# A change to a kernel

A Trainium2 kernel in raw Bass. Each change is traced through the code before it is run; then its result is given, and at the end why.

## The inputs

The reference program's inputs, by name, type and shape:

~~~text
L0_attn_inputs_embeds: float32 [8, 256, 128]
L0_attn_Wqkv: float32 [12, 384, 128]
L0_attn_bqkv: float32 [12, 384]
L0_attn_Wproj: float32 [12, 128, 128]
L0_attn_bproj: float32 [12, 128]
L0_ffn_q_w: float32 [128, 128]
L0_ffn_k_w: float32 [128, 128]
L0_ffn_v_w: float32 [128, 128]
L0_ffn_out_w: float32 [128, 128]
L0_ffn_gate_w: float32 [128, 128]
L0_ffn_gate_b: float32 [128]
L0_ffn_scale_w: float32 [16, 8]
L0_ffn_n1_g: float32 [128]
L0_ffn_n1_b: float32 [128]
L0_ffn_n2_g: float32 [128]
L0_ffn_n2_b: float32 [128]
L0_ffn_moe_gate_w: float32 [128, 8]
L0_ffn_moe_gate_b: float32 [8]
L0_ffn_w1: float32 [8, 128, 256]
L0_ffn_b1: float32 [8, 256]
L0_ffn_ln_g: float32 [8, 256]
L0_ffn_ln_b: float32 [8, 256]
L0_ffn_w2: float32 [8, 256, 128]
L0_ffn_b2: float32 [8, 128]
L0_ffn_res_scale: float32 [8]
~~~

## The kernel

This version passes the check below. Parts that the changes do not touch are left out, as marked.

~~~python
import numpy as np
import concourse.bass as bass
from concourse import mybir
from concourse.alu_op_type import AluOpType as ALU
from contextlib import ExitStack
fp32 = mybir.dt.float32
bf16 = mybir.dt.bfloat16
u32 = mybir.dt.uint32
ACT = mybir.ActivationFunctionType
AX = mybir.AxisListType
P = 128
B, T, C = 8, 256, 128
TT = T // P
NT = B * TT
L = 12
H = 16
HD = C // H
E, F = 8, 256
FC = F // P
GB = 4
Q4 = 4
# ... lines 22 to 27 stand in the diff
WCOLS = CQB
BQ = C + B
def build(nc, x_d, lw_d, lb_d, fw, consts, out_d):
    ctx = ExitStack()
    with ctx:
        def sb(name, shape, dt=fp32):
            return ctx.enter_context(nc.sbuf_tensor(name, shape, dt))
        def sem(name):
            return ctx.enter_context(nc.semaphore(name))
        X = sb("X", [P, B, TT, C])
# ... lines 38 to 44 left out
        IDN = sb("IDN", [P, P])
# ... lines 46 to 72 left out
        VT = sb("VT", [P, NT + TT, H, HD])
        VS = sb("VS", [P, NSLOT, TT, H, QW])
        PT = sb("PT", [P, 4, 2, T])
        STK = sb("STK", [P, 2, NSLOT, H, T], bf16)
        QS, KS = STK[:, 0], STK[:, 1]
        TH = sb("TH", [P, NT, P])
        X2 = sb("X2", [P, NT, C])
# ... lines 80 to 82 left out
        RC = sb("RC", [P, 2, H])
# ... lines 84 to 88 left out
        ROWS = sb("ROWS", [P, 4, C])
        MG = sb("MG", [P, E])
        ER = sb("ER", [P, 3, E])
        NH = sb("NH", [P, NT])
        ST = sb("ST", [P, NT, 6])
        MV = sb("MV", [P, NT, 2])
        VE = sb("VE", [P, NT])
# ... lines 96 to 105 stand in the diff
        B1F = TH[0:3].rearrange("p n c -> p (n c)")
        B2F = X2[0:3, 0:E].rearrange("p n c -> p (n c)")
        B1P = sb("B1P", [P, E * F], bf16)
# ... lines 109 to 128 stand in the diff
        def batches(ap):
            return ap.rearrange("p (b c) -> p b c", b=GB)
        s_const = sem("const_loaded")
        s_x = sem("x_loaded")
        s_w = [sem(f"layer_weights_loaded_{u}") for u in range(2)]
        s_zero = sem("pool_constants_set")
# ... lines 135 to 170 left out
        s_mv = sem("mean_variance_ready")
        s_ve = sem("variance_plus_eps_ready")
        s_rs = sem("rstd_ready")
# ... lines 174 to 189 left out
        s_stk = [sem(f"stack_loaded_{u}") for u in range(NSLOT)]
# ... lines 191 to 201 left out
        s_vs = sem("batch_values_ready")
# ... lines 203 to 218 left out
        s_xn = sem("x2_normalised")
        s_xg = sem("x2_scaled")
        s_x2 = sem("x2_ready")
        s_x2t = sem("x2_transposed")
        s_x2c = sem("x2t_copied")
        s_lg = sem("logits_done")
# ... lines 225 to 247 stand in the diff
        XN = X[:].rearrange("p b t c -> p (b t) c")
        cols = lambda i: slice(4 * P * i, 4 * P * (i + 1))
        flat = lambda ap: ap.rearrange("p a c -> p (a c)")
        XTF = XT[:].rearrange("p b t -> p (b t)")
        SROW = 3 * QW
        KEXP, KMAX = SROW + 3, 2 * QW + HD
        @block.sync
        def _(sp):
            sp.dma_start(AVG[:], consts["avg"]).then_inc(s_const, 16)
            for i in range(4):
                sp.dma_start(X[:, 2 * i:2 * i + 2], x_d[2 * i:2 * i + 2].rearrange("b (p t) c -> p b t c", t=TT)).then_inc(s_x, 16)
            sp.dma_start(IDN[:], consts["ident"]).then_inc(s_const, 16)
            sp.dma_start(MASK[:], consts["mask"]).then_inc(s_const, 16)
            sp.dma_start(DIAG[:], consts["diag"]).then_inc(s_const, 16)
            sp.dma_start(B1F, fw["b1"].broadcast_to([3, E * F])).then_inc(s_eb, 16)
            sp.dma_start(ALF[:], consts["alf"]).then_inc(s_eb, 16)
            sp.dma_start(B2F, fw["b2"].broadcast_to([3, E * C])).then_inc(s_ebp, 16)
# ... lines 265 to 270 stand in the diff
                    sp.dma_start(WL[:, u, 0:WCOLS], lw_d[bass.ds(2 * i + u + 2, 1)].rearrange("l p c -> p (l c)")).then_inc(s_w[u], 16)
                    sp.dma_start(BR[:, u, :], lb_d[bass.ds(2 * i + u + 2, 1), :].broadcast_to([B, 2 * C])).then_inc(s_w[u], 16)
            for n, w in QW_.items():
                sp.dma_start(w[:], fw[n]).then_inc(s_wf, 16)
            sp.dma_start(SWC[:], fw["swc"]).then_inc(s_wf, 16)
            sp.dma_start(EM[:], consts["em"]).then_inc(s_wf, 16)
            sp.dma_start(GBH[:, 0:1], fw["gb"]).then_inc(s_we, 16)
            sp.dma_start(ROWS[:], fw["rows"].broadcast_to([P, 4 * C]).rearrange("p (r c) -> p r c", r=4)).then_inc(s_we, 16)
            sp.dma_start(ER[:], fw["er"].broadcast_to([P, 3 * E]).rearrange("p (r c) -> p r c", r=3)).then_inc(s_we, 16)
            sp.dma_start(MG[:], fw["mg"]).then_inc(s_we, 16)
            sp.dma_start(W1[:], fw["w1"]).then_inc(s_we, 16)
            sp.dma_start(W2[:], fw["w2"]).then_inc(s_we, 16)
            sp.dma_start(LNW[:], fw["lnw"]).then_inc(s_we, 16)
# ... lines 284 to 292 left out
            def load_stack(n, slot):
# ... lines 294 to 296 left out
                row = 0
                for part, times in ((0, 3), (1, 2), (2, 1)):
                    for _ in range(times):
                        sp.dma_start(QS[HD * row:HD * (row + 1), slot], q[part]).then_inc(s_stk[slot], 16)
                        row += 1
                row = 0
                for parts in (3, 2, 1):
                    sp.dma_start(KS[HD * row:HD * (row + parts), slot], k[0:HD * parts]).then_inc(s_stk[slot], 16)
# ... lines 305 to 317 left out
            def sp_step(i, c, last):
                b = NSLOT * i + c
                if not last and c > 0:
                    sp.wait_ge(s_qk, 16 * b)
                    load_stack(b + 2, (c + 2) % NSLOT)
                if not last:
                    for half in range(2):
                        load_shift(b + 1, (c + 1) % NSLOT, half)
            sp_step(0, 0, False)
# ... lines 327 to 332 stand in the diff
                             ACC[:, 4 * i:4 * i + 4].rearrange("p (b t) c -> p b t c", t=TT)).then_inc(s_out, 16)
            sp.wait_ge(s_out, 64)
# ... lines 335 to 340 stand in the diff
            nc.gpsimd.tensor_copy(RT[:], IDN[:].unsqueeze(1).broadcast_to([P, B, C])).then_inc(s_zero, 1)
            nc.gpsimd.tensor_copy(IA[:, 1], IDN[:].unsqueeze(1).broadcast_to([P, B, C])).then_inc(s_zero, 1)
            with pool.Fori(0, L) as l:
                pool.wait_ge(s_kv, l + 1)
                nc.gpsimd.tensor_tensor(V8[0:B], KV[0:B, C:].unsqueeze(1).broadcast_to([B, B, C]),
# ... lines 346 to 357 stand in the diff
                t = slice(4 * i, 4 * i + 4)
                pool.wait_ge(s_mv, i + 1)
                nc.gpsimd.tensor_scalar(VE[:, t], MV[:, t, 1], EPS, None, ALU.add).then_inc(s_ve, 1)
                pool.wait_ge(s_ve, i + 1)
                nc.gpsimd.tensor_tensor(RS[:, t], VE[:, t], NH[:, t], ALU.pow).then_inc(s_rs, 1)
            for i in range(4):
                rstd(i)
            for i in range(4):
                k, c = flat(KF)[:, cols(i)], cols(i)
                pool.wait_ge(s_k1, i + 1)
                nc.gpsimd.tensor_tensor(k, k, KP[:, 0, c], ALU.subtract).then_inc(s_k1r, 1)
            for i in range(4):
                k, c = flat(KF)[:, cols(i)], cols(i)
                pool.wait_ge(s_k2, i + 1)
                nc.gpsimd.tensor_tensor(KP[:, 2, c], k, KP[:, 1, c], ALU.subtract).then_inc(s_k3, 1)
            def batch_values(b, slot):
                nc.gpsimd.tensor_copy(VS[:, slot, :, :, 0:HD], VT[:, bass.ds(b * TT, TT)]).then_inc(s_vs, 1)
            def shift_parts(n, half, first=False):
# ... lines 376 to 379 left out
                else:
                    pool.wait_ge(s_vs, NSLOT)
                nc.gpsimd.tensor_copy(SH[:, half, 1], SHF[:, half]).then_inc(s_shc, 1)
                pool.wait_ge(s_shc, m + 1)
                nc.gpsimd.tensor_tensor(SH[:, half, 2], SHF[:, half], SH[:, half, 1], ALU.subtract).then_inc(s_shd, 1)
# ... lines 385 to 389 left out
            def pool_step(i, c):
                b = NSLOT * i + c
                if c > 0:
                    pool.wait_ge(s_pv, 8 * b)
                    alone(pool, s_shd, 2 * b + 2)
                    batch_values(b + 2, (c + 2) % NSLOT)
                    pool.wait_ge(s_vs, b + 3)
# ... lines 397 to 399 left out
            with pool.Fori(0, 2) as i:
                for u in range(3):
                    pool_step(i, 1 + u)
            for i in range(4):
                pool.wait_ge(s_shd, 16)
                t = slice(4 * i, 4 * i + 4)
                pool.wait_ge(s_mv, i + 5)
# ... lines 407 to 437 stand in the diff
            pe.wait_ge(s_const, 64)
            pe.wait_ge(s_x, 64)
            for g in range(2):
                for t in range(TT):
                    last = mm(batches(bank(g, 0)), AVG[:], X[:, GB * g:GB * (g + 1), t, :], start=t == 0, stop=t == TT - 1)
                last.then_inc(s_mrow, 1)
            for b in range(B):
                for t in range(TT):
                    last = mm(bank(0, 1)[:, b:b + 1], X[:, b, t, :], AVG[:, 0:1], start=t == 0, stop=t == TT - 1)
# ... lines 447 to 459 left out
            pe.wait_ge(s_zero, 5)
            with pe.Fori(0, L // 2) as i:
                for u in range(2):
# ... lines 463 to 471 left out
                    mm(bank(0, 3)[0:B, 0:2 * C], MEAN[:], W[:, CKT:CKT + 2 * C], start=True, stop=True).then_inc(s_row, 1)
                    mm(bank(1, 3)[:, 0:B], W[:, CQT:CQT + C], MEAN[:], start=True, stop=True).then_inc(s_qbd, 1)
                    pe.wait_ge(s_v8, l + 1)
                    for g in range(2):
                        pe.wait_ge(s_pc, 2 * l + g + 1)
                        for q in range(Q4):
                            quad = slice(QW * q, QW * (q + 1))
# ... lines 479 to 641 left out
            for i in range(4):
                pe.wait_ge(s_otc, i + 1)
                mm(PS[:, 4 + i, :], QW_["gw"][:], flat(OT)[:, cols(i)], start=True, stop=True).then_inc(s_gt, 1)
            for i in range(4):
                pe.wait_ge(s_og, i + 1)
                for k in range(4):
                    last = mm(PS[:, i, k * P:(k + 1) * P], OT[:, 4 * i + k, :], QW_["ow"][:], start=True, stop=True)
                last.then_inc(s_at, 1)
            for i in range(4):
                pe.wait_ge(s_x2, i + 1)
                for k in range(4):
                    last = nc.tensor.transpose(PS[:, 4 + i, k * P:(k + 1) * P], X2[:, 4 * i + k, :], IDN[:])
                last.then_inc(s_x2t, 1)
            pe.wait_ge(s_we, 16 * 7)
            for i in range(4):
                pe.wait_ge(s_x2c, i + 1)
                for k in range(4):
# ... lines 659 to 699 stand in the diff
            for i, (g, k) in enumerate(((0, 3), (1, 3), (0, 0), (1, 0))):
                act.wait_ge(s_xct, i + 1)
                copy(XT[:, 2 * i:2 * i + 2, :], bank(g, k).rearrange("p (b t) -> p b t", b=2)).then_inc(s_xt, 1)
            act.wait_ge(s_zero, 5)
            nc.scalar.copy(MSUM[:, 0:1], IDN[:, 0:1]).then_inc(s_rt, 1)
            nc.scalar.copy(MSUM[:, 1:2], IDN[:, 0:1]).then_inc(s_rt, 1)
            with act.Fori(0, L) as l:
                for g in range(2):
                    act.wait_ge(s_p, 2 * l + g + 1)
                    copy(GV[:, GB * g:GB * (g + 1), :], batches(bank(g, 0))).then_inc(s_pc, 1)
                for g in range(2):
                    act.wait_ge(s_r, 2 * l + g + 1)
                    copy(RT[:, GB * g:GB * (g + 1), :], batches(bank(g, 3))).then_inc(s_rt, 1)
# ... lines 713 to 716 left out
                for g in range(2):
                    act.wait_ge(s_u, 2 * l + g + 1)
                    copy(U[:, GB * g:GB * (g + 1), :], batches(bank(g, 3))).then_inc(s_uc, 1)
# ... lines 720 to 727 left out
            for i in range(4):
                act.wait_ge(s_x1t, i + 1)
                copy(XTF[:, cols(i)], PS[:, i, :]).then_inc(s_xtc, 1)
            for i in range(4):
                act.wait_ge(s_kd, i + 1)
                nc.scalar.activation(flat(KF)[:, cols(i)], PS[:, i, :], ACT.Copy, scale=SCALE).then_inc(s_kf, 1)
            for i in range(4):
                act.wait_ge(s_kf, i + 1)
                copy(KP[:, 0, cols(i)], flat(KF)[:, cols(i)]).then_inc(s_k1, 1)
                act.wait_ge(s_z, i + 1)
                nc.scalar.activation(flat(TH[:])[:, cols(i)], PS[:, 4 + i, :], ACT.Tanh, scale=0.5).then_inc(s_th, 1)
            for i in range(4):
                act.wait_ge(s_qs, i + 1)
                copy(QP[:, 0, cols(i)], flat(QF)[:, cols(i)]).then_inc(s_q1, 1)
                act.wait_ge(s_k1r, i + 1)
                copy(KP[:, 1, cols(i)], flat(KF)[:, cols(i)]).then_inc(s_k2, 1)
            for i in range(4):
                act.wait_ge(s_q1r, i + 1)
                copy(QP[:, 1, cols(i)], flat(QF)[:, cols(i)]).then_inc(s_q2, 1)
            def copy_out(b, g, slot):
                act.wait_ge(s_pv, 8 * b + 2 * g + 2)
                copy(OTS[:, slot, g, :], PS[:, 6, 0:T]).then_inc(s_ot, 1)
# ... lines 750 to 767 left out
            copy_out(7, 3, 7 % NSLOT)
            for i in range(4):
                act.wait_ge(s_ott, i + 1)
                copy(flat(OT)[:, cols(i)], PS[:, i, :]).then_inc(s_otc, 1)
            act.wait_ge(s_gbh, 1)
            for i in range(4):
                act.wait_ge(s_gt, i + 1)
                nc.scalar.activation(flat(TH[:])[:, cols(i)], PS[:, 4 + i, :], ACT.Tanh, scale=0.5, bias=GBH[:, 1:2]).then_inc(s_tg, 1)
            for i in range(4):
                act.wait_ge(s_x2t, i + 1)
# ... lines 778 to 800 stand in the diff
            nc.vector.memset(ONE3[:], 0.0).then_inc(s_eb, 1)
            nc.vector.memset(B1P[:].bitcast(u32), 0).then_inc(s_eb, 1)
            dve.wait_ge(s_eb, 34)
            nc.vector.memset(ONE3[0:3, :], 1.0).then_inc(s_eb, 1)
            dve.wait_ge(s_ebp, 17)
            for full, parts, done, k in ((B1F, B1P, s_eb, 35), (B2F, B2P, s_ebp, 17)):
                nc.vector.tensor_copy(parts[0:3], full).then_inc(done, 1)
                dve.wait_ge(done, k + 1)
                nc.vector.scalar_tensor_tensor(full, parts[0:3], ALF[:, 0:1], full, ALU.mult, ALU.add).then_inc(done, 1)
# ... lines 810 to 812 left out
                nc.vector.scalar_tensor_tensor(full, parts[0:3], ALF[:, 1:2], full, ALU.mult, ALU.add).then_inc(done, 1)
                dve.wait_ge(done, k + 4)
                nc.vector.tensor_copy(parts[0:3], full).then_inc(done, 1)
            for g in range(2):
                dve.wait_ge(s_mrow, g + 1)
                for t in range(TT):
# ... lines 819 to 821 left out
                    tt(xg, xg, batches(bank(g, 0)), ALU.subtract).then_inc(s_xc, 1)
            nc.vector.tensor_copy(MEAN[:], bank(0, 1)[:, 0:B]).then_inc(s_mean, 1)
            nc.vector.tensor_copy(MEAN0[:], bank(0, 1)[:, 0:B]).then_inc(s_zero, 1)
# ... lines 825 to 827 left out
            dve.wait_ge(s_zero, 5)
            with dve.Fori(0, L // 2) as i:
                for u in range(2):
                    l = 2 * i + u
                    dve.wait_ge(s_row, l + 1)
                    tt(KV[0:B, :], bank(0, 3)[0:B, 0:2 * C], BR[:, u, :], ALU.add).then_inc(s_kv, 1)
                    dve.wait_ge(s_qbd, l + 1)
                    nc.vector.tensor_scalar(WL[:, u, CQB:CQB + B], bank(1, 3)[:, 0:B], WL[:, u, CBQ:CBQ + 1], None, ALU.add).then_inc(s_qb, 1)
# ... lines 836 to 842 left out
                    for g in range(2):
                        dve.wait_ge(s_a, 2 * l + g + 1)
                        tt(IA[:, u, GB * g:GB * (g + 1), :], batches(bank(g, 2)),
                           IDN[:].unsqueeze(1).broadcast_to([P, GB, C]), ALU.add).then_inc(s_ia, 1)
# ... lines 847 to 854 left out
            for g in range(2):
                dve.wait_ge(s_r, 2 * L + g + 1)
                tt(IR[:, GB * g:GB * (g + 1), :], batches(bank(g, 3)),
                   IDN[:].unsqueeze(1).broadcast_to([P, GB, C]), ALU.add).then_inc(s_ir, 1)
            dve.wait_ge(s_mean, L + 1)
            tt(MSUM[:], MEAN[:], MEAN0[:], ALU.add).then_inc(s_ms, 1)
# ... lines 861 to 869 left out
            def statistics(src, i, k0):
                for k in range(4):
                    o = nc.vector.bn_stats(ST[:, 4 * i + k, :], src(k))
                o.then_inc(s_st, 1)
                dve.wait_ge(s_st, k0 + i + 1)
                for k in range(4):
                    o = nc.vector.bn_aggr(MV[:, 4 * i + k, :], ST[:, 4 * i + k, :])
                o.then_inc(s_mv, 1)
# ... lines 878 to 896 left out
            for i in range(4):
                q = flat(QF)[:, cols(i)]
                dve.wait_ge(s_q1, i + 1)
                tt(q, q, QP[:, 0, cols(i)], ALU.subtract).then_inc(s_q1r, 1)
            for i in range(4):
                dve.wait_ge(s_q2, i + 1)
                tt(QP[:, 2, cols(i)], flat(QF)[:, cols(i)], QP[:, 1, cols(i)], ALU.subtract).then_inc(s_q3, 1)
# ... lines 904 to 909 left out
            def shift_part(n, half, first=False):
# ... lines 911 to 916 left out
                tt(SHF[:, half], PS[0:H, 7, 0:P], SH[:, half, 0], ALU.subtract).then_inc(s_shb, 1)
            def normalise(b, qt):
                dve.wait_ge(s_tr, 2 * b + qt + 1)
                o = PS[:, 7, :].rearrange("p (h d) -> p h d", d=QW)
                nc.vector.reciprocal(RC[:, qt, :], o[:, :, HD]).then_inc(s_rc, 1)
                dve.wait_ge(s_rc, 2 * b + qt + 1)
                tt(ON[:, bass.ds(2 * b + qt, 1), :].rearrange("p o (h d) -> p (o h) d", d=HD), o[:, :, 0:HD],
                   RC[:, qt, :].unsqueeze(2).broadcast_to([P, H, HD]), ALU.mult).then_inc(s_on, 1)
# ... lines 925 to 952 left out
            nc.vector.tensor_scalar(GBH[:, 1:2], GBH[:, 0:1], 0.5, None, ALU.mult).then_inc(s_gbh, 1)
            for i in range(4):
                dve.wait_ge(s_tg, i + 1)
                o = flat(OT)[:, cols(i)]
                nc.vector.scalar_tensor_tensor(o, flat(TH[:])[:, cols(i)], 1.0, o, ALU.add, ALU.mult).then_inc(s_og, 1)
            quad = lambda ap, i: ap[:, 4 * i:4 * i + 4, :]
            row = lambda r: ROWS[:, r, :].unsqueeze(1).broadcast_to([P, 4, C])
            for i in range(4):
                dve.wait_ge(s_at, i + 1)
                nc.vector.scalar_tensor_tensor(quad(X2, i), PS[:, i, :].rearrange("p (k c) -> p k c", k=4), 0.5, quad(XN, i),
# ... lines 963 to 978 stand in the diff
                ins.then_inc(s_rch, 1)
                dve.wait_ge(s_rch, chain[0])
            per = lambda a: a[:].unsqueeze(2).broadcast_to([P, NT, E])
            each = lambda r: ER[:, r, :].unsqueeze(1).broadcast_to([P, NT, E])
            lg, t8, l2 = (a[:] for a in RT8)
            top1, key1, top2, key2, diff, expd = R1
            red = lambda out, in_, op=ALU.max: nc.vector.tensor_reduce(out[:], in_, AX.X, op)
            dve.wait_ge(s_lg, 1)
            link(tt(lg, PS[:, 0, 0:NT * E].rearrange("p (n e) -> p n e", n=NT), each(0), ALU.add))
            link(red(top1, lg))
            link(tt(t8, lg, per(top1), ALU.is_equal))
            link(tt(t8, t8, each(2), ALU.mult))
            link(red(key1, t8))
            link(tt(t8, each(2), per(key1), ALU.is_equal))
            link(nc.vector.scalar_tensor_tensor(l2, t8, -3.0e38, lg, ALU.mult, ALU.add))
            link(red(top2, l2))
            link(tt(t8, l2, per(top2), ALU.is_equal))
            link(tt(t8, t8, each(2), ALU.mult))
# ... lines 997 to 1064 stand in the diff
        q = i // QW
        a = (i % QW) // HD * HD
        mask[i, q, a:a + HD] = SCALE
# ... lines 1068 to 1073 stand in the diff
    Wq, Wk, Wv = Wqkv[:, :C], Wqkv[:, C:2 * C], Wqkv[:, 2 * C:]
    lw = np.ascontiguousarray(np.concatenate([bqkv[:, :C, None], bproj[:, :, None], t(Wk), t(Wv), t(Wq), t(Wproj), Wq], axis=2))
    return lw, np.ascontiguousarray(bqkv[:, C:])
def kernel(**inputs):
    import concourse.bacc as bacc
    from concourse.bass_utils import run_bass_kernel_spmd
    a = {k.replace("L0_", ""): np.asarray(v) for k, v in inputs.items()}
    lw, lb = layer_pack(a["attn_Wqkv"], a["attn_bqkv"], a["attn_Wproj"], a["attn_bproj"])
    order = list(range(1, E)) + [0]
    col = lambda v: np.ascontiguousarray(v.reshape(-1, 1))
    by_unit = lambda v: v[order].reshape(E, FC, P).transpose(2, 1, 0)
    index = np.arange(E, 0, -1).astype(np.float32)
# ... lines 1086 to 1103 left out
~~~

## The check

Each version is built for the chip and then run in the instruction-level simulator with its race detector on. The run must end, and the outputs must be finite and agree with the reference within bounds. A version can fail by a data race, a semaphore race, a deadlock, NaN or inf, wrong values, a read of memory that it has not written, or a refusal by the build. The simulator fills memory that was never written with NaN and refuses most reads of bytes that still belong to an earlier tile.

## Change 1, to the kernel above

~~~diff
--- before.py
+++ after.py
@@ -22,6 +22,8 @@
 QW = P // Q4
 EPS = 1e-5
 SCALE = float(np.float32(1.0) / np.sqrt(np.float32(HD)))
+NS = (NT * P + (E - 1) * (P - 1)) // P
+NX = NS + 2
 NSLOT = 3
 CBQ, CBP, CKT, CVT, CQT, CPT, CQN = 0, 1, 2, 2 + C, 2 + 2 * C, 2 + 3 * C, 2 + 4 * C
 CQB = CQN + C
@@ -96,10 +98,17 @@
         RS = sb("RS", [P, NT])
         OT = QF
         late = STK[:].rearrange("p a b c d -> p (a b c d)").bitcast(fp32)
-        HN = late[:, 0:2048].rearrange("p (u k f) -> p u k f", u=2, k=4)
-        GT = late[:, 2048:4096].rearrange("p (u c t) -> p u c t", u=2, c=FC)
-        ACC = late[:, 4096:6144].rearrange("p (n c) -> p n c", n=NT)
-        X2T = late[:, 6144:8192]
+        la = [0]
+        def late_piece(n):
+            la[0] += n
+            return late[:, la[0] - n:la[0]]
+        X2T = late_piece(NT * P)
+        ACC = late_piece(NT * C).rearrange("p (n c) -> p n c", n=NT)
+        XS = late_piece(4 * C).rearrange("p (u k c) -> p u k c", u=2, k=2)
+        YS = late_piece(4 * C).rearrange("p (u k c) -> p u k c", u=2, k=2)
+        XST = late_piece(4 * P).rearrange("p (u t) -> p u t", u=2)
+        HN = late_piece(4 * F).rearrange("p (u k f) -> p u k f", u=2, k=2)
+        GT = late_piece(4 * F).rearrange("p (u c t) -> p u c t", u=2, c=FC)
         W1 = sb("W1", [P, E, F])
         W2 = sb("W2", [P, E, FC, C])
         LNW = sb("LNW", [P, 2, FC, E])
@@ -109,20 +118,39 @@
         B2P = sb("B2P", [P, E * C], bf16)
         ONE3 = sb("ONE3", [P, P], bf16)
         ALF = sb("ALF", [3, 2])
-        ST2 = sb("ST2", [P, 2, 4, 6])
-        MV2 = sb("MV2", [P, 2, 4, 2])
-        VE2 = sb("VE2", [P, 2, 4])
-        NG2 = sb("NG2", [P, 2, 4])
-        RS2 = sb("RS2", [P, 2, 4])
-        NB2 = sb("NB2", [P, 2, 4])
-        MK = sb("MK", [P, NT])
-        RT8 = [sb(f"RT8_{n}", [P, NT, E]) for n in range(3)]
-        OH = sb("OH", [P, NT, E])
+        ST2 = sb("ST2", [P, 2, 2, 6])
+        MV2 = sb("MV2", [P, 2, 2, 2])
+        VE2 = sb("VE2", [P, 2, 2])
+        RS2 = sb("RS2", [P, 2, 2])
+        NB = sb("NB", [P, NT])
+        vals = VT[:].rearrange("p n h d -> p (n h d)")
+        va = [0]
+        def value_piece(n, a, b):
+            va[0] += n
+            return vals[:, va[0] - n:va[0]].rearrange("p (a b) -> p a b", a=a)
+        RT8 = [value_piece(NT * E, NT, E) for n in range(3)]
+        OH = value_piece((NT + 1) * E, NT + 1, E)
+        BASE = value_piece(NT * E, NT, E)
+        UNIT = value_piece(P * 2, 2, P)
+        SC_ = value_piece(E * NT + E * E + NX, 1, E * NT + E * E + NX)[:, 0]
+        FULL = value_piece(E * NT, E, NT)
+        BEFORE = value_piece(E * E, E, E)
+        LATER = value_piece(NX * (E - 2), NX, E - 2)
+        TILES = SC_[:, 0:E * NT].rearrange("p (e k) -> p e k", e=E)
+        LOWER = SC_[:, E * NT:E * NT + E * E].rearrange("p (e d) -> p e d", e=E)
+        TILE = SC_[:, E * NT + E * E:]
+        NTILE, START = sb("NTILE", [P, E]), sb("START", [P, E])
+        SLOT, TEXP = sb("SLOT", [P, NT]), sb("TEXP", [P, NX])
+        SLOTI = sb("SLOTI", [P, NT], u32)
+        TEXPI = sb("TEXPI", [P, NX], u32)
         R1 = [sb(f"R1_{n}", [P, NT]) for n in range(6)]
         RSC = sb("RSC", [P, NT])
         WS = sb("WS", [P, NT])
+        SW = sb("SW", [P, NT])
         PS = ctx.enter_context(nc.psum_tensor("PS", [P, 8, 512], fp32))
         scr = nc.dram_tensor("parts", (2, H, 3, HD, (NT + TT) * P), bf16).ap()
+        xs_d = nc.dram_tensor("sorted_x2", (NS * P, C), fp32).ap()
+        ys_d = nc.dram_tensor("sorted_outputs", (NS * P, C), fp32).ap()
         scm = nc.dram_tensor("shifts", (NSLOT, 3, H, T), bf16).ap()
         def bank(g, k):
             return PS[:, 4 * g + k, :]
@@ -225,23 +253,40 @@
         s_rch = sem("routing_steps")
         s_ed = sem("second_weight_exponential")
         s_oh = sem("routing_ready")
-        s_acc = sem("expert_output_cleared")
+        s_zf = sem("sorted_rows_cleared")
+        s_vsz = sem("values_cleared")
+        s_sc = sem("slot_constants_loaded")
+        s_rk = sem("ranks_done")
+        s_slot = sem("slots_ready")
+        s_te = sem("tile_experts_ready")
+        s_sct = sem("x2_scattered")
+        s_xs = [sem(f"sorted_x2_loaded_{u}") for u in range(2)]
+        s_xst = sem("sorted_x2_transposed")
+        s_xsc = sem("sorted_x2t_copied")
         s_h1 = sem("hidden_done")
         s_st2 = sem("hidden_statistics_taken")
         s_mv2 = sem("hidden_mean_variance")
         s_ve2 = sem("hidden_variance_plus_eps")
-        s_rs2a = sem("hidden_rstd")
-        s_rs2 = sem("hidden_rstd_and_shift")
+        s_rs2 = sem("hidden_rstd")
         s_nrm = sem("hidden_normalised")
         s_td = sem("hidden_transposed")
         s_gl = sem("gelu_ready")
         s_y = sem("expert_output_done")
-        s_sel = sem("expert_output_selected")
-        s_mk = sem("expert_mask_ready")
+        s_yc = sem("expert_output_copied")
+        s_ys = [sem(f"sorted_outputs_stored_{u}") for u in range(2)]
+        s_got = [sem(f"outputs_gathered_{u}") for u in range(4)]
+        s_nb = sem("shift_ready")
+        s_wx = sem("weighted_x2_ready")
         s_xb = sem("x1_plus_bias_ready")
-        s_f1, s_f2, s_f3, s_f4, s_f5 = (sem(f"final_{n}") for n in ("scaled", "weighted", "normalised", "gained", "summed"))
+        s_f1, s_f2, s_f3 = (sem(f"final_{n}") for n in ("weighted", "centred", "summed"))
         s_fo = sem("output_rows_ready")
         block = ctx.enter_context(nc.Block())
+        NPAIR = NS // 2
+        assert NS % 2 == 0 and NPAIR % 2 == 1
+        def tile_experts(engine, first, n):
+            return nc.values_load_multi_w_load_instructions(
+                TEXPI[0:1, bass.ds(first, n)], engines=(engine,), min_val=0, max_val=E - 2,
+                skip_runtime_bounds_check_because="it counts E - 2 comparisons")[1]
         def alone(engine, semaphore, value):
             engine.wait_ge(semaphore, value)
             engine.nop(nofuse=True)
@@ -265,6 +310,8 @@
             for u in range(2):
                 sp.dma_start(WL[:, u, 0:WCOLS], lw_d[u]).then_inc(s_w[u], 16)
                 sp.dma_start(BR[:, u, :], lb_d[u:u + 1, :].broadcast_to([B, 2 * C])).then_inc(s_w[u], 16)
+            sp.wait_ge(s_vsz, 1)
+            sp.dma_start(xs_d.rearrange("(p n) c -> p (n c)", p=P), VS[:].rearrange("p a b c d -> p (a b c d)")[:, 0:NS * C]).then_inc(s_zf, 16)
             with sp.Fori(0, L // 2 - 1) as i:
                 for u in range(2):
                     sp.wait_ge(s_mean, 2 * i + u + 2)
@@ -327,6 +374,27 @@
             with sp.Fori(0, 2) as i:
                 for u in range(3):
                     sp_step(i, 1 + u, False)
+            sp.wait_ge(s_vs, NSLOT + 6)
+            sp.dma_start(UNIT, consts["unit"].rearrange("p (a b) -> p a b", a=2)).then_inc(s_sc, 16)
+            sp.dma_start(SC_, consts["slots"].broadcast_to([P, E * NT + E * E + NX])).then_inc(s_sc, 16)
+            sp.wait_ge(s_sct, 16 * NT)
+            def load_sorted(m, u):
+                if not isinstance(m, int) or m > 1:
+                    sp.wait_ge(s_xst, m + 1 - 2)
+                sp.dma_start(XS[:, u], xs_d[bass.ds(2 * m * P, 2 * P)].rearrange("(k p) c -> p k c", k=2)).then_inc(s_xs[u], 16)
+            def store_outputs(m, u):
+                sp.wait_ge(s_yc, m + 1)
+                sp.dma_start(ys_d[bass.ds(2 * m * P, 2 * P)].rearrange("(k p) c -> p k c", k=2), YS[:, u]).then_inc(s_ys[u], 16)
+            for m in range(4):
+                load_sorted(m, m % 2)
+            with sp.Fori(0, NPAIR // 2 - 2) as i:
+                for u in range(2):
+                    load_sorted(2 * i + u + 4, u)
+                    store_outputs(2 * i + u, u)
+            for m in range(NPAIR - 5, NPAIR):
+                if m + 4 < NPAIR:
+                    load_sorted(m + 4, m % 2)
+                store_outputs(m, m % 2)
             for i in range(4):
                 sp.wait_ge(s_fo, i + 1)
                 sp.dma_start(out_d[2 * i:2 * i + 2].rearrange("b (p t) c -> p b t c", t=TT),
@@ -335,6 +403,7 @@
         @block.gpsimd
         def _(pool):
             nc.gpsimd.memset(B2P[:], 0.0).then_inc(s_ebp, 1)
+            nc.gpsimd.memset(VS[:], 0.0).then_inc(s_vsz, 1)
             nc.gpsimd.memset(KV[:], 0.0).then_inc(s_zero, 1)
             nc.gpsimd.memset(V8[:], 0.0).then_inc(s_zero, 1)
             pool.wait_ge(s_const, 64)
@@ -346,12 +415,11 @@
                                         DIAG[:].unsqueeze(2).broadcast_to([B, B, C]), ALU.mult).then_inc(s_v8, 1)
             nc.gpsimd.memset(NH[:], -0.5).then_inc(s_stk0, 1)
             nc.gpsimd.memset(VT[:, NT:], 0.0).then_inc(s_stk0, 1)
-            nc.gpsimd.memset(VS[:], 0.0).then_inc(s_zero, 1)
+            pool.wait_ge(s_zf, 16)
+            nc.gpsimd.memset(VS[:, :, :, :, HD:HD + 1], 1.0).then_inc(s_zero, 1)
             pool.wait_ge(s_zero, 6)
-            nc.gpsimd.memset(VS[:, :, :, :, HD:HD + 1], 1.0).then_inc(s_zero, 1)
+            nc.gpsimd.memset(STK[:].bitcast(u32), 0).then_inc(s_zero, 1)
             pool.wait_ge(s_zero, 7)
-            nc.gpsimd.memset(STK[:].bitcast(u32), 0).then_inc(s_zero, 1)
-            pool.wait_ge(s_zero, 8)
             nc.gpsimd.memset(KS[SROW:SROW + 3], 1.0).then_inc(s_stk0, 1)
             pool.wait_ge(s_stk0, 3)
             def rstd(i):
@@ -407,31 +475,45 @@
                 nc.gpsimd.tensor_scalar(VE[:, t], MV[:, t, 1], EPS, None, ALU.add).then_inc(s_ve, 1)
                 pool.wait_ge(s_ve, i + 5)
                 nc.gpsimd.tensor_tensor(RS[:, t], VE[:, t], NH[:, t], ALU.pow).then_inc(s_rs, 1)
-            nc.gpsimd.memset(ACC, 0.0).then_inc(s_acc, 1)
             nc.gpsimd.tensor_tensor(XN, XN, ROWS[:, 3, :].unsqueeze(1).broadcast_to([P, NT, C]), ALU.add).then_inc(s_xb, 1)
-            def hidden_rstd(n, u):
-                alone(pool, s_mv2, n + 1)
-                nc.gpsimd.tensor_scalar(NG2[:, u], MV2[:, u, :, 0], -1.0, None, ALU.mult).then_inc(s_ve2, 1)
+            pool.wait_ge(s_slot, 1)
+            for n in range(NT):
+                nc.gpsimd.indirect_dma_start(xs_d, bass.IndirectOffsetOnAxis(SLOTI[:, n:n + 1], 0), X2[:, n, :], None).then_inc(s_sct, 16)
+            def hidden_rstd(m, u):
+                alone(pool, s_mv2, m + 1)
                 nc.gpsimd.tensor_scalar(VE2[:, u], MV2[:, u, :, 1], EPS, None, ALU.add).then_inc(s_ve2, 1)
-                alone(pool, s_ve2, 2 * n + 2)
-                nc.gpsimd.tensor_tensor(RS2[:, u], VE2[:, u], NH[:, 0:4], ALU.pow).then_inc(s_rs2a, 1)
-                pool.wait_ge(s_rs2a, n + 1)
-                nc.gpsimd.tensor_tensor(NB2[:, u], NG2[:, u], RS2[:, u], ALU.mult).then_inc(s_rs2, 1)
-            hidden_rstd(0, 0)
-            pool.wait_ge(s_oh, 1)
-            with pool.Fori(0, E - 1) as x:
-                for q in range(4):
-                    hidden_rstd(4 * x + q + 1, (q + 1) % 2)
-                    if q == 0:
-                        alone(pool, s_sel, 4 * x + 2)
-                        nc.gpsimd.tensor_copy(MK[:], OH[:, :, bass.ds(x + 1, 1)].rearrange("p n o -> p (n o)")).then_inc(s_mk, 1)
-            for r in (2, 3):
-                for i in range(4):
-                    t = slice(4 * i, 4 * i + 4)
-                    pool.wait_ge(s_mv, 4 * r + i + 1)
-                    nc.gpsimd.tensor_scalar(VE[:, t], MV[:, t, 1], EPS, None, ALU.add).then_inc(s_ve, 1)
-                    pool.wait_ge(s_ve, 4 * r + i + 1)
-                    nc.gpsimd.tensor_tensor(RS[:, t], VE[:, t], NH[:, t], ALU.pow).then_inc(s_rs, 1)
+                alone(pool, s_ve2, m + 1)
+                nc.gpsimd.tensor_tensor(RS2[:, u], VE2[:, u], NH[:, 0:2], ALU.pow).then_inc(s_rs2, 1)
+            with pool.Fori(0, NPAIR // 2) as i:
+                for u in range(2):
+                    hidden_rstd(2 * i + u, u)
+            hidden_rstd(NPAIR - 1, 0)
+            def gather(i):
+                for n in range(4 * i, 4 * i + 4):
+                    nc.gpsimd.indirect_dma_start(ACC[:, n, :], None, ys_d, bass.IndirectOffsetOnAxis(SLOTI[:, n:n + 1], 0)).then_inc(s_got[i], 16)
+            def late_rstd(r, i):
+                t = slice(4 * i, 4 * i + 4)
+                pool.wait_ge(s_mv, 4 * r + i + 1)
+                nc.gpsimd.tensor_scalar(VE[:, t], MV[:, t, 1], EPS, None, ALU.add).then_inc(s_ve, 1)
+                pool.wait_ge(s_ve, 4 * r + i + 1)
+                nc.gpsimd.tensor_tensor(RS[:, t], VE[:, t], NH[:, t], ALU.pow).then_inc(s_rs, 1)
+            for u in range(2):
+                pool.wait_ge(s_ys[u], 16 * ((NPAIR + 1 - u) // 2))
+            gather(0)
+            gather(1)
+            late_rstd(2, 0)
+            gather(2)
+            late_rstd(2, 1)
+            gather(3)
+            late_rstd(2, 2)
+            late_rstd(2, 3)
+            for i in range(4):
+                late_rstd(3, i)
+                t = slice(4 * i, 4 * i + 4)
+                pool.wait_ge(s_rs, 13 + i)
+                nc.gpsimd.tensor_tensor(VE[:, t], MV[:, t, 0], RS[:, t], ALU.mult).then_inc(s_nb, 1)
+                pool.wait_ge(s_nb, 2 * i + 1)
+                nc.gpsimd.tensor_scalar(NB[:, t], VE[:, t], -1.0, None, ALU.mult).then_inc(s_nb, 1)
         @block.tensor
         def _(pe):
             mm = nc.tensor.matmul
@@ -659,41 +741,67 @@
                     n = 4 * i + k
                     last = mm(PS[:, 0, n * E:(n + 1) * E], X2T[:, n * P:(n + 1) * P], MG[:], start=True, stop=True)
             last.then_inc(s_lg, 1)
-            def hidden(x, q):
-                for k in range(4):
-                    out = PS[:, 2 * (q % 2) + k // 2, :].rearrange("p (k f) -> p k f", k=2)
-                    if k % 2 == 0:
-                        mm(out, ONE3[:], B1P[:, bass.ds(x * F, F)].unsqueeze(1).broadcast_to([P, 2, F]), start=True, stop=False)
-                    n = 4 * q + k
-                    last = mm(out[:, k % 2, :], X2T[:, n * P:(n + 1) * P], W1[:, bass.ds(x, 1), :].rearrange("p o f -> p (o f)"),
-                              start=False, stop=k % 2 == 1)
+            pe.wait_ge(s_sc, 32)
+            pe.wait_ge(s_oh, 1)
+            rank = PS[:, 1, 0:(NT + 1) * E].rearrange("p (n e) -> p n e", e=E)
+            mm(rank, UNIT[:, 0], OH, start=True, stop=False)
+            for n in range(NT):
+                last = mm(rank[:, n + 1:], UNIT[:, 1], OH[:, n:n + 1].broadcast_to([P, NT - n, E]), start=False, stop=n == NT - 1)
+            last.then_inc(s_rk, 1)
+            def turn_x(h, u):
+                pe.wait_ge(s_xs[u], 16 * h + 16)
+                for k in range(2):
+                    last = nc.tensor.transpose(PS[:, 4 + u, k * P:(k + 1) * P], XS[:, u, k], IDN[:])
+                last.then_inc(s_xst, 1)
+            def hidden(m, u, x):
+                pe.wait_ge(s_xsc, m + 1)
+                for k in range(2):
+                    out = PS[:, u, k * F:(k + 1) * F]
+                    mm(out, ONE3[:], B1P[:, bass.ds(x[k] * F, F)], start=True, stop=False)
+                    last = mm(out, XST[:, u, k * P:(k + 1) * P], W1[:, bass.ds(x[k], 1), :].rearrange("p o f -> p (o f)"),
+                              start=False, stop=True)
                 last.then_inc(s_h1, 1)
+            def turn_hidden(m, u):
+                pe.wait_ge(s_nrm, m + 1)
+                for c in range(FC):
+                    for k in range(2):
+                        last = nc.tensor.transpose(PS[:, 2 + u, (2 * c + k) * P:(2 * c + k + 1) * P], HN[:, u, k, c * P:(c + 1) * P], IDN[:])
+                last.then_inc(s_td, 1)
+            def output(m, u, x):
+                pe.wait_ge(s_gl, m + 1)
+                for k in range(2):
+                    out = PS[:, 6 + u, k * C:(k + 1) * C]
+                    mm(out, ONE3[:], B2P[:, bass.ds(x[k] * C, C)], start=True, stop=False)
+                    for c in range(FC):
+                        last = mm(out, GT[:, u, c, k * P:(k + 1) * P], W2[:, bass.ds(x[k], 1), c, :].rearrange("p o c -> p (o c)"),
+                                  start=False, stop=c == FC - 1)
+                last.then_inc(s_y, 1)
             pe.wait_ge(s_eb, 40)
             pe.wait_ge(s_ebp, 22)
-            pe.wait_ge(s_oh, 1)
-            hidden(0, 0)
-            with pe.Fori(0, E - 1) as x:
-                for q in range(4):
-                    n = 4 * x + q
-                    pe.wait_ge(s_nrm, n + 1)
-                    hidden(x + (q + 1) // 4, (q + 1) % 4)
-                    pe.wait_ge(s_nrm, n + 2)
-                    pe.wait_ge(s_gl, 2 * n + 1)
-                    for c in range(FC):
-                        for k in range(4):
-                            last = nc.tensor.transpose(PS[:, 4 + c, k * P:(k + 1) * P], HN[:, q % 2, k, c * P:(c + 1) * P], IDN[:])
-                        last.then_inc(s_td, 1)
-                    for p in ([q - 1] if q in (1, 2) else [2, 3] if q == 3 else []):
-                        n = 4 * x + p
-                        pe.wait_ge(s_gl, 2 * n + 3)
-                        pe.wait_ge(s_sel, n + 1)
-                        out = PS[:, 6 + p % 2, :].rearrange("p (k c) -> p k c", k=4)
-                        mm(out, ONE3[:], B2P[:, bass.ds(x * C, C)].unsqueeze(1).broadcast_to([P, 4, C]), start=True, stop=False)
-                        for k in range(4):
-                            for c in range(FC):
-                                last = mm(out[:, k, :], GT[:, p % 2, c, k * P:(k + 1) * P],
-                                          W2[:, bass.ds(x, 1), c, :].rearrange("p o c -> p (o c)"), start=False, stop=k == 3 and c == FC - 1)
-                        last.then_inc(s_y, 1)
+            pe.wait_ge(s_te, 1)
+            x = tile_experts(mybir.EngineType.PE, 0, 4)
+            turn_x(0, 0)
+            turn_x(0, 1)
+            hidden(0, 0, x[0:2])
+            turn_x(1, 0)
+            hidden(1, 1, x[2:4])
+            turn_hidden(0, 0)
+            with pe.Fori(0, NPAIR // 2 - 1) as i:
+                x = tile_experts(mybir.EngineType.PE, 4 * i, 8)
+                for u in range(2):
+                    m = 2 * i + u
+                    turn_x(i + 1 + u, 1 - u)
+                    hidden(m + 2, u, x[4 + 2 * u:6 + 2 * u])
+                    turn_hidden(m + 1, 1 - u)
+                    output(m, u, x[2 * u:2 * u + 2])
+            m = NPAIR - 3
+            x = tile_experts(mybir.EngineType.PE, 2 * m, 6)
+            hidden(m + 2, 0, x[4:6])
+            turn_hidden(m + 1, 1)
+            output(m, 0, x[0:2])
+            turn_hidden(m + 2, 0)
+            output(m + 1, 1, x[2:4])
+            output(m + 2, 0, x[4:6])
         @block.scalar
         def _(act):
             copy = lambda out, in_: nc.scalar.activation(out, in_, ACT.Copy)
@@ -778,23 +886,32 @@
                 copy(X2T[:, cols(i)], PS[:, 4 + i, :]).then_inc(s_x2c, 1)
             act.wait_ge(s_rch, 12)
             nc.scalar.activation(R1[5][:], R1[4][:], ACT.Exp).then_inc(s_ed, 1)
-            nc.scalar.copy(RC[:, 0, 0:1], IDN[:, 0:1]).then_inc(s_nrm, 1)
-            nc.scalar.copy(RC[:, 0, 1:2], IDN[:, 0:1]).then_inc(s_gl, 1)
-            def normalise_hidden(n, u):
-                act.wait_ge(s_rs2, n + 1)
-                for k in range(4):
-                    o = nc.scalar.activation(HN[:, u, k, :], PS[:, 2 * u + k // 2, (k % 2) * F:(k % 2 + 1) * F], ACT.Identity,
-                                             scale=RS2[:, u, k:k + 1], bias=NB2[:, u, k:k + 1])
-                o.then_inc(s_nrm, 1)
-            normalise_hidden(0, 0)
-            with act.Fori(0, E - 1) as x:
-                for q in range(4):
-                    n = 4 * x + q
-                    normalise_hidden(n + 1, (q + 1) % 2)
+            def gelu(m, u, x):
+                alone(act, s_td, m + 1)
+                for k in range(2):
                     for c in range(FC):
-                        alone(act, s_td, 2 * n + c + 1)
-                        nc.scalar.activation(GT[:, q % 2, c, :], PS[:, 4 + c, :], ACT.Gelu,
-                                             scale=LNW[:, 0, c, bass.ds(x, 1)], bias=LNW[:, 1, c, bass.ds(x, 1)]).then_inc(s_gl, 1)
+                        o = nc.scalar.activation(GT[:, u, c, k * P:(k + 1) * P], PS[:, 2 + u, (2 * c + k) * P:(2 * c + k + 1) * P], ACT.Gelu,
+                                                 scale=LNW[:, 0, c, bass.ds(x[k], 1)], bias=LNW[:, 1, c, bass.ds(x[k], 1)])
+                o.then_inc(s_gl, 1)
+            def copy_output(h, u, m):
+                if not isinstance(h, int) or h > 0:
+                    act.wait_ge(s_ys[u], 16 * h)
+                act.wait_ge(s_y, m + 1)
+                copy(YS[:, u].rearrange("p k c -> p (k c)"), PS[:, 6 + u, 0:2 * C]).then_inc(s_yc, 1)
+            act.wait_ge(s_te, 1)
+            gelu(0, 0, tile_experts(mybir.EngineType.Activation, 0, 2))
+            with act.Fori(0, NPAIR // 2) as i:
+                x = tile_experts(mybir.EngineType.Activation, 4 * i, 8)
+                for u in range(2):
+                    m = 2 * i + 1 + u
+                    gelu(m, 1 - u, x[2 + 2 * u:4 + 2 * u])
+                    copy_output(i, u, m - 1)
+            copy_output(NPAIR // 2, 0, NPAIR - 1)
+            for i in range(4):
+                act.wait_ge(s_nb, 2 * i + 2)
+                for n in range(4 * i, 4 * i + 4):
+                    o = nc.scalar.activation(ACC[:, n, :], ACC[:, n, :], ACT.Identity, scale=RS[:, n:n + 1], bias=NB[:, n:n + 1])
+                o.then_inc(s_fo, 1)
         @block.vector
         def _(dve):
             tt = nc.vector.tensor_tensor
@@ -963,16 +1080,18 @@
                                                ALU.mult, ALU.add).then_inc(s_xp, 1)
                 dve.wait_ge(s_xp, i + 1)
                 statistics(lambda k: X2[:, 4 * i + k, :], i, 4)
-            for i in range(4):
-                dve.wait_ge(s_rs, 4 + i + 1)
-                for k in range(4):
-                    n = 4 * i + k
-                    o = nc.vector.tensor_scalar(X2[:, n, :], X2[:, n, :], MV[:, n, 0:1], RS[:, n:n + 1], ALU.subtract, ALU.mult)
+            stt = nc.vector.scalar_tensor_tensor
+            for i in range(4):
+                dve.wait_ge(s_mv, 4 + i + 1)
+                for n in range(4 * i, 4 * i + 4):
+                    o = stt(X2[:, n, :], X2[:, n, :], MV[:, n, 0:1], ROWS[:, 0, :], ALU.subtract, ALU.mult)
                 o.then_inc(s_xn, 1)
                 dve.wait_ge(s_xn, i + 1)
-                tt(quad(X2, i), quad(X2, i), row(0), ALU.mult).then_inc(s_xg, 1)
-                dve.wait_ge(s_xg, i + 1)
-                tt(quad(X2, i), quad(X2, i), row(1), ALU.add).then_inc(s_x2, 1)
+                dve.wait_ge(s_rs, 4 + i + 1)
+                for n in range(4 * i, 4 * i + 4):
+                    o = stt(X2[:, n, :], X2[:, n, :], RS[:, n:n + 1], ROWS[:, 1, :], ALU.mult, ALU.add)
+                o.then_inc(s_x2, 1)
+            dve.wait_ge(s_vs, NSLOT + 6)
             chain = [0]
             def link(ins):
                 chain[0] += 1
@@ -997,68 +1116,88 @@
             link(red(key2, t8))
             link(tt(diff[:], top2[:], top1[:], ALU.subtract))
             link(tt(key1[:], key1[:], key2[:], ALU.min))
-            link(tt(OH[:], each(2), per(key1), ALU.is_equal))
-            link(tt(t8, OH[:], each(1), ALU.mult))
+            link(tt(OH[:, 0:NT], each(2), per(key1), ALU.is_equal))
+            nc.vector.memset(OH[:, NT:], 0.0).then_inc(s_oh, 1)
+            link(tt(t8, OH[:, 0:NT], each(1), ALU.mult))
             link(red(RSC, t8, ALU.add))
             dve.wait_ge(s_ed, 1)
             link(nc.vector.tensor_scalar(key1[:], expd[:], 1.0, None, ALU.add))
             link(nc.vector.reciprocal(key2[:], key1[:]))
             link(tt(top1[:], expd[:], key2[:], ALU.mult))
-            tt(WS[:], top1[:], key2[:], ALU.add).then_inc(s_oh, 1)
-            dve.wait_ge(s_acc, 1)
-            nc.vector.tensor_copy(RC[:, 1, 1:2], IDN[:, 0:1]).then_inc(s_sel, 1)
-            nc.vector.tensor_copy(RC[:, 1, 2:3], IDN[:, 0:1]).then_inc(s_sel, 1)
-            def hidden_statistics(n, u):
-                dve.wait_ge(s_h1, n + 1)
-                for k in range(4):
-                    o = nc.vector.bn_stats(ST2[:, u, k, :], PS[:, 2 * u + k // 2, (k % 2) * F:(k % 2 + 1) * F])
+            link(tt(WS[:], top1[:], key2[:], ALU.add))
+            rank = PS[:, 1, 0:(NT + 1) * E].rearrange("p (n e) -> p n e", e=E)
+            dve.wait_ge(s_rk, 1)
+            link(tt(FULL, rank[:, NT, :].unsqueeze(2).broadcast_to([P, E, NT]), TILES, ALU.is_gt))
+            link(red(NTILE, FULL, ALU.add))
+            link(tt(BEFORE, LOWER, NTILE[:].unsqueeze(1).broadcast_to([P, E, E]), ALU.mult))
+            link(red(START, BEFORE, ALU.add))
+            link(stt(BASE, START[:].unsqueeze(1).broadcast_to([P, NT, E]), float(P), rank[:, 0:NT, :], ALU.mult, ALU.add))
+            link(tt(BASE, BASE, OH[:, 0:NT], ALU.mult))
+            link(red(SLOT, BASE, ALU.add))
+            nc.vector.tensor_copy(SLOTI[:], SLOT[:]).then_inc(s_slot, 1)
+            link(tt(LATER, TILE.unsqueeze(2).broadcast_to([P, NX, E - 2]), START[:, 2:E].unsqueeze(1).broadcast_to([P, NX, E - 2]), ALU.is_ge))
+            link(red(TEXP, LATER, ALU.add))
+            nc.vector.tensor_copy(TEXPI[:], TEXP[:]).then_inc(s_te, 1)
+            link(tt(SW[:], RSC[:], WS[:], ALU.mult))
+            link(nc.vector.tensor_scalar(diff[:], WS[:], 1.0, None, ALU.add))
+            for n in range(NT):
+                o = nc.vector.tensor_scalar(TH[:, n, :], X2[:, n, :], diff[:, n:n + 1], None, ALU.mult)
+            o.then_inc(s_wx, 1)
+            def copy_x(m, u):
+                dve.wait_ge(s_xst, m + 1)
+                if not isinstance(m, int) or m > 1:
+                    dve.wait_ge(s_h1, m + 1 - 2)
+                nc.vector.tensor_copy(XST[:, u], PS[:, 4 + u, 0:2 * P]).then_inc(s_xsc, 1)
+            def hidden_statistics(m, u):
+                dve.wait_ge(s_h1, m + 1)
+                for k in range(2):
+                    o = nc.vector.bn_stats(ST2[:, u, k, :], PS[:, u, k * F:(k + 1) * F])
                 o.then_inc(s_st2, 1)
-                alone(dve, s_st2, n + 1)
-                for k in range(4):
+                alone(dve, s_st2, m + 1)
+                for k in range(2):
                     o = nc.vector.bn_aggr(MV2[:, u, k, :], ST2[:, u, k, :])
                 o.then_inc(s_mv2, 1)
+            def hidden_normalise(m, u):
+                dve.wait_ge(s_rs2, m + 1)
+                for k in range(2):
+                    o = nc.vector.tensor_scalar(HN[:, u, k, :], PS[:, u, k * F:(k + 1) * F], MV2[:, u, k, 0:1], RS2[:, u, k:k + 1],
+                                                ALU.subtract, ALU.mult)
+                o.then_inc(s_nrm, 1)
+            copy_x(0, 0)
+            copy_x(1, 1)
             hidden_statistics(0, 0)
-            with dve.Fori(0, E - 1) as x:
-                for q in range(4):
-                    hidden_statistics(4 * x + q + 1, (q + 1) % 2)
-                    for p in ([q - 1] if q in (1, 2) else [2, 3] if q == 3 else []):
-                        dve.wait_ge(s_y, 4 * x + p + 1)
-                        alone(dve, s_mk, x + 1)
-                        nc.vector.copy_predicated(quad(ACC, p), MK[:, 4 * p:4 * p + 4].bitcast(u32).unsqueeze(2).broadcast_to([P, 4, C]),
-                                                  PS[:, 6 + p % 2, :].rearrange("p (k c) -> p k c", k=4)).then_inc(s_sel, 1)
-            dve.wait_ge(s_sel, 4 * (E - 1) + 2)
+            copy_x(2, 0)
+            with dve.Fori(0, NPAIR // 2 - 1) as i:
+                for u in range(2):
+                    m = 2 * i + u
+                    hidden_statistics(m + 1, 1 - u)
+                    hidden_normalise(m, u)
+                    copy_x(m + 3, 1 - u)
+            m = NPAIR - 3
+            hidden_statistics(m + 1, 1)
+            hidden_normalise(m, 0)
+            hidden_statistics(m + 2, 0)
+            hidden_normalise(m + 1, 1)
+            hidden_normalise(m + 2, 0)
             dve.wait_ge(s_xb, 1)
-            stt = nc.vector.scalar_tensor_tensor
-            for i in range(4):
-                for k in range(4):
-                    n = 4 * i + k
-                    o = stt(ACC[:, n, :], ACC[:, n, :], RSC[:, n:n + 1], X2[:, n, :], ALU.mult, ALU.add)
+            for i in range(4):
+                dve.wait_ge(s_got[i], 64)
+                for n in range(4 * i, 4 * i + 4):
+                    o = stt(ACC[:, n, :], ACC[:, n, :], SW[:, n:n + 1], TH[:, n, :], ALU.mult, ALU.add)
                 o.then_inc(s_f1, 1)
                 dve.wait_ge(s_f1, i + 1)
-                for k in range(4):
-                    n = 4 * i + k
-                    o = stt(ACC[:, n, :], ACC[:, n, :], WS[:, n:n + 1], X2[:, n, :], ALU.mult, ALU.add)
+                statistics(lambda k: ACC[:, 4 * i + k, :], i, 8)
+                dve.wait_ge(s_mv, 8 + i + 1)
+                for n in range(4 * i, 4 * i + 4):
+                    o = stt(ACC[:, n, :], ACC[:, n, :], MV[:, n, 0:1], ROWS[:, 2, :], ALU.subtract, ALU.mult)
                 o.then_inc(s_f2, 1)
-                dve.wait_ge(s_f2, i + 1)
-                statistics(lambda k: ACC[:, 4 * i + k, :], i, 8)
             for i in range(4):
                 dve.wait_ge(s_rs, 8 + i + 1)
-                for k in range(4):
-                    n = 4 * i + k
-                    o = nc.vector.tensor_scalar(ACC[:, n, :], ACC[:, n, :], MV[:, n, 0:1], RS[:, n:n + 1], ALU.subtract, ALU.mult)
+                for n in range(4 * i, 4 * i + 4):
+                    o = stt(ACC[:, n, :], ACC[:, n, :], RS[:, n:n + 1], XN[:, n, :], ALU.mult, ALU.add)
                 o.then_inc(s_f3, 1)
                 dve.wait_ge(s_f3, i + 1)
-                tt(quad(ACC, i), quad(ACC, i), row(2), ALU.mult).then_inc(s_f4, 1)
-                dve.wait_ge(s_f4, i + 1)
-                tt(quad(ACC, i), quad(ACC, i), quad(XN, i), ALU.add).then_inc(s_f5, 1)
-                dve.wait_ge(s_f5, i + 1)
                 statistics(lambda k: ACC[:, 4 * i + k, :], i, 12)
-            for i in range(4):
-                dve.wait_ge(s_rs, 12 + i + 1)
-                for k in range(4):
-                    n = 4 * i + k
-                    o = nc.vector.tensor_scalar(ACC[:, n, :], ACC[:, n, :], MV[:, n, 0:1], RS[:, n:n + 1], ALU.subtract, ALU.mult)
-                o.then_inc(s_fo, 1)
 def host_consts():
     mask = np.zeros((P, Q4, QW), np.float32)
     for i in range(P):
@@ -1068,6 +1207,8 @@
     return {"avg": np.full((P, P), 1.0 / T, np.float32), "ident": np.eye(P, dtype=np.float32), "mask": mask,
             "diag": (np.eye(B) * T).astype(np.float32),
             "alf": np.array([[0, 0], [-1, 0], [-1, -1]], np.float32),
+            "unit": np.concatenate([np.triu(np.ones((P, P)), 1), np.ones((P, P))], axis=1).astype(np.float32),
+            "slots": np.concatenate([np.tile(P * np.arange(NT), E), np.tril(np.ones((E, E)), -1).reshape(-1), np.arange(NX)])[None].astype(np.float32),
             "em": np.kron(np.eye(H), np.ones((HD, HD))).astype(np.float32)}
 def layer_pack(Wqkv, bqkv, Wproj, bproj):
     t = lambda a: np.swapaxes(a, 1, 2)
~~~

### Trace

1. Hunks in order.
 - Constants: NS and NX.
 - `late` views of STK: X2T, ACC, XS, YS, XST, HN, GT.
 - Smaller ST2/MV2/VE2/RS2. RT8, OH, UNIT, SC_ and others become views of VT. New NTILE, START, SLOT, TEXP, SLOTI, TEXPI, SW, NB, and DRAM `xs_d`, `ys_d`.
 - Semaphores renamed or added; `tile_experts`.
 - SP: VS zeros to `xs_d`, UNIT/SC_ loads, sorted loads and stores.
 - Pool: VS memset moved, s_zero renumbered, scatter, rstd, gather, final shift.
 - PE: rank in bank 1, pipeline in banks 0-7.
 - ACT: gelu, output copy, last normalisation.
 - DVE: X2 scaling, slots, pipeline, final.
 - Host constants.

2. Sizes. NS = (2048+889)//128 = 22, NX = 24, NPAIR = 11, so both asserts hold. STK is 24576 bf16 = 12288 fp32 per partition; the pieces total 2048+2048+512*3+1024*2 = 7680. VT holds 18*128 = 2304 fp32; the pieces total 384+136+128+256+216+128+64+144 = 1456. `NS * C` = 2816 fits VS's 3072. New standalone tensors are small and large ones moved into VT. Closed.

3. Does the VT reuse overwrite live values? `batch_values` runs for 0-2 (the wait `s_vs, b + 3` at b=1 needs 4) and for b+2 = 3..8, giving 9. Both SP and DVE wait `s_vs, NSLOT + 6` = 9 first. The shift code around 376 is partly left out; the printed VT reader is closed.

4. VS and s_zero. Pool memsets VS and increments s_vsz; SP copies it to `xs_d`; Pool waits `s_zf, 16` before writing the ones column. s_zero reaches 5 from four Pool writes and MEAN0, then 6 (ones), then 7 (STK); the printed waits are 5, 6 and 7. Unseen lines could wait for 8, but no printed one does. SP's s_vsz wait comes before its layer loop, and the memset depends on nothing. No cycle.

5. Routing arithmetic. `min(key1, key2)` with descending keys picks the later of two distinct experts, so column 0 of OH is never hot. Seven groups then need at most 22 tiles. UNIT[:,0] is strictly upper, so as lhsT it counts k<m; UNIT[:,1] adds earlier n to `rank[:, n + 1:]`, whose 16-n rows match `NT - n`. The first matmul starts all 136 columns of bank 1; the others accumulate. START uses the strict lower triangle. SLOT = 128*START + rank lies below 2816 and is unique. TEXP makes six comparisons, so 0..6, equal to e-1. Exact in fp32.

6. Visibility in routing. `link` waits after each step. OH's memset follows the awaited OH write, so s_oh >= 1 covers both. DVE has no s_sc wait, but s_rk comes from PE, which waited 32. `s_rch, 12` is still the `diff` step; `diff` is rewritten only after s_ed. PSUM operands: `rank` is the only PSUM input of each instruction. PE writes bank 1 again only after s_te, which follows the last rank read. Closed.

7. Scatter. s_slot follows s_lg, hence all X2 writes; `xs_d` was zeroed under s_zf, which Pool waited for. The 16 scatters go to distinct rows, and SP waits for the total 256. Padding rows remain zero, so var+eps stays positive. Could the detector merge the scatters as overlapping? Their actual rows are disjoint; the Trainium skill only demands unique indices within one DMA.

8. PE loop. Prelude: turn 0,1, hidden 0, turn 2, hidden 1, turn_hidden 0. Loop m=0..7: turn m+3, hidden m+2, turn_hidden m+1, output m. Tail m=8: hidden 10, turn_hidden 9, output 8, turn_hidden 10, outputs 9 and 10. Indices: at i=3 tiles 12..19 are loaded; the tail loads 16..21, with `x[4:6]` being pair 10. ACT's last load is 16..23, which NX=24 covers.

9. Bank reuse. Turn m+3 overwrites pair m+1's bank; hidden m+1 already waited `s_xsc` m+2. Hidden m+2 overwrites bank u; turn_hidden m already waited for s_nrm m+1. Turn_hidden m+1 overwrites the bank gelu m-1 read; output m-1 waited s_gl m. Output m overwrites what copy_output m-2 read: ACT order is gelu 0, gelu 1, copy 0, gelu 2, so gelu m's count comes after copy m-2. The skill's PSUM page calls ScalarE's queue strict FIFO, and semaphore updates attached to engine instructions fire at completion. Closed. Each `start=True` clears bits of a bank whose earlier column group has already finished, so data stays.

10. SBUF reuse. XS: load m waits s_xst m-1. XST: copy m waits s_h1 m-1. HN: norm m follows stat m+1, so hidden m+1, issued after turn_hidden m-1; matmuls complete in program order. Norm 10 follows stat 10, after turn_hidden 8. GT: gelu m waits turn_hidden m, issued after output m-2. YS: copy waits `16 * h`. RS2 m follows stat m, after norm m-2. MV2 is re-read by DVE after s_rs2, which passed through Pool's s_mv2 wait.

11. Deadlock trial. Store m on SP waits output m, which needs turn m+3, whose load was issued before store m-1. At m=0: loads 0-3 are issued up front, loads 2 and 3 needing turns 0 and 1. DVE copy 3 needs turn 3, which precedes turn_hidden 1. At m=7, turn_hidden 8 needs norm 8 after stat 9, and hidden 9 precedes it. Tail: norm 9 follows stat 10, and hidden 10 precedes turn_hidden 9. SP loop 3 trips: loads 4..9, stores 0..5; then load 10, stores 6..10. No cycle. Each s_xs and s_ys has one transfer in flight.

12. Gather and ending. Pool waits s_ys 96 and 80: six and five stores, all rows. s_got[i] >= 64 is the full total of four. Algebra: (ACC*RSC+X2)*WS+X2 = ACC*SW + X2*(1+WS), matching. s_wx and s_f2 are never awaited: is that a same-engine race? After TH, copy_x(0) increments s_xsc, PE answers with s_h1, and DVE waits for it. After ACC quad 0's f2, DVE waits s_f1=2 from a later instruction; quad 3 is read after s_f3 >= 3. FIFO completion covers both.

13. Last rounds. Pool's late_rstd(2,0) needs only gather 0; s_rs, s_mv and s_ve numbers run 9-12 then 13-16. VE is overwritten after s_rs 13+i, when its read has ended. ACT waits `s_nb` 2i+2, which follows statistics 12+i, so its in-place ACC write follows DVE's reads. SP stores under s_fo. X2's split scaling waits s_mv, s_xn and s_rs and equals the old formula.

14. Weighing. No fault stands. Riskiest is GT/bank-6 reuse through ACT and PE order, closed by `pe.wait_ge(s_gl, m + 1)` and `alone(act, s_td, m + 1)`. Remaining doubt is the register loads and indirect transfers, whose builder behaviour is not printed. The forecast is a pass.

Verdict before the run: it passes the check (chance of passing: 77 in 100).

### Result

The version passed the check.

## Why change 1 passed

A near version deadlocked:

~~~text
DeadlockException: Deadlock detected!
simulate(): machine quiescent with 6 timeline(s) still parked — deadlock:
  Core 0: PE waits for ACT, ACT waits for PE.
  The program has branches, so an instruction said to be still to come may never run.
  Core 0: PE is stuck at I-4705 (FusedRegOps, just before kernel.py:776): expert_output_copied (Sem229) is 0 and must be >= 1. ACT I-3583 (Activation, kernel.py:809) would add 1, but ACT is stuck at it; 2 more instructions would add to it.
[cut]
~~~

From that version to this one:

~~~diff
--- before.py
+++ after.py
@@ -770,6 +770,4 @@
             def output(m, u, x):
                 pe.wait_ge(s_gl, m + 1)
-                if not isinstance(m, int) or m > 1:
-                    pe.wait_ge(s_yc, m + 1)
                 for k in range(2):
                     out = PS[:, 6 + u, k * C:(k + 1) * C]
~~~

The easiest place to break is reuse of banks 6 and 7. `output(m, u, x)` overwrites `PS[:, 6 + u, ...]`, which `copy_output` of pair m-2 read. What keeps this right is `pe.wait_ge(s_gl, m + 1)` together with ACT's order: gelu 0, gelu 1, copy 0, gelu 2, copy 1, gelu 3. Gelu m stands behind copy m-2, and the Trainium skill's PSUM page calls the ScalarE queue strict FIFO with engine updates at completion. The count m+1 therefore also proves copy m-2 finished.

The near version added `pe.wait_ge(s_yc, m + 1)`. In the loop `m = 2 * i + u` is not a Python int, so the guard `not isinstance(m, int) or m > 1` lets the wait through on the first trip, with value 1. That count is pair 0's own copy, which waits `act.wait_ge(s_y, m + 1)`, raised only by the output being held back. The message matches: `expert_output_copied` "is 0 and must be >= 1", with PE and ACT waiting for each other. It names the ACT Activation that would add 1; that it is stuck on `s_y` is likely, since the text is cut. Deciding rule, from the code: a wait for a buffer's release must prove that the previous user has finished, rather than count the current one, and here `s_gl` already proves it.

The trace in hindsight. The forecast was right. Step 9 decided it: it set gelu m behind copy m-2 and so closed bank 6+u without any `s_yc` wait on PE; step 11 found no cycle in the pipeline. The recounted figures hold: 7680 and 1456 fp32 pieces, pairs 0 to 10, tiles 16 to 23 in ACT's last load, 96 and 80 for `s_ys`. Step 5 leans on the left-out contents of `ER` for descending keys, and step 3 on the partly left-out shift code. The result settles, for the checker, the doubts in step 14 about register loads and indirect transfers, and step 12's unawaited `s_wx` and `s_f2`. It settles nothing about the chip.

To carry over. When a loop is software-pipelined across engines, check that each buffer-release wait counts the previous user of that slot rather than the current one, and whether an existing wait through an in-order queue already implies it. Evaluate `isinstance(m, int)` guards at the first loop trip, where a register index lets the wait through.
